# A change to a kernel

A Trainium2 kernel in raw Bass. Each change is traced through the code before it is run; then its result is given, and at the end why.

## The inputs

From the reference program:

~~~python
kernel_name = 'mk_gnn_preln_d2_gnn_r8_7c23f2'
~~~

The reference program's inputs, by name, type and shape:

~~~text
x: float32 [1250, 512]
src: int32 [20000]
dst: int32 [20000]
edge_attr_64: float32 [20000, 64]
L0_gnn_eps: float32 []
L0_gnn_W1: float32 [512, 1024]
L0_gnn_b1: float32 [1024]
L0_gnn_g1: float32 [1024]
L0_gnn_be1: float32 [1024]
L0_gnn_W2: float32 [1024, 512]
L0_gnn_b2: float32 [512]
L0_gnn_g2: float32 [512]
L0_gnn_be2: float32 [512]
L1_gnn_W1: float32 [1088, 512]
L1_gnn_b1: float32 [512]
L1_gnn_W2: float32 [512, 512]
L1_gnn_b2: float32 [512]
L1_gnn_W3: float32 [1024, 512]
L1_gnn_b3: float32 [512]
L1_gnn_W4: float32 [512, 512]
L1_gnn_b4: float32 [512]
L1_gnn_gamma: float32 [512]
L1_gnn_beta: float32 [512]
~~~

## The kernel

This version passes the check below. Parts that the changes do not touch are left out, as marked.

~~~python
from contextlib import ExitStack
import concourse.bass as bass
from concourse import mybir
ALU = mybir.AluOpType
ACT = mybir.ActivationFunctionType
F32 = mybir.dt.float32
F32R = mybir.dt.float32r
F16 = mybir.dt.float16
I16 = mybir.dt.int16
I32 = mybir.dt.int32
AX = mybir.AxisListType
P = 128
NODES, DIM, HID0, EDGE_DIM = 1250, 512, 1024, 64
EDGES = 20000
NT = -(-NODES // P)
NP = NT * P
KD = DIM // P
KH = HID0 // P
GROUP = 4
RING = 4
TILES = -(-EDGES // (GROUP * RING * P)) * GROUP * RING
GROUPS = TILES // GROUP
PAIRS = TILES // 2
R_LOW, R_EXTRA, R_NEXT, R_WRAP, R_MIN, R_MORE, R_MANY, R_WORDS = 0, 1, 2, 3, 4, 6, 8, 10
R_USED = 3
HALVES = 2
DW = 40
KEYS = NT * DW
# ... lines 29 to 38 left out
SLOT = 3
ASLOT = 3
# ... lines 41 to 55 left out
PW = 2 * P
EDGE_PAIRS = -(-EDGES // PW)
LAST = (EDGE_PAIRS - 1) // 2
EDGE_TILES = -(-EDGES // P)
# ... lines 60 to 65 stand in the diff
assert NODES <= NW <= NP
LN_EPS = BN_EPS = 1e-5
Z_MAX = 20.0
# ... lines 69 to 79 left out
def gnn_kernel(nc, x, src_cols, dst_cols, dst_rows, edge_attr_t, eps, cols, rows, w01, w02,
               w1, w2, w3, w4, out):
    ctx = ExitStack()
    with ctx:
        place = [nc.sbuf_base + (-nc.sbuf_base) % 64]
        def sb(name, shape, dt=F32, at=None):
            size = 2 if dt in (F16, I16) else 4
            for n in shape[1:]:
                size *= n
            if at is None:
                at = place[0]
                place[0] += size + (-size) % 32
            return nc.alloc_sbuf_tensor_at(name, shape, dt, offset=at), at + size + (-size) % 32
        X, _ = sb("x_nodes", [P, NT, DIM])
        h_at = place[0]
        H, agg_at = sb("h_nodes", [P, NT, DIM])
        AGG, _ = sb("agg_nodes", [P, NT, DIM])
        t1_at = place[0]
        T1, _ = sb("act_t", [P, KD, NP])
        h1t_at = place[0]
        H1T, _ = sb("hidden_t", [P, KH, NP])
        wa_at = place[0]
        WA, wb_at = sb("weights_a", [P, 2 * KD, DIM])
        WB, w2_at = sb("weights_b", [P, 2 * KD, DIM])
        WA0 = WA[:, :, :].rearrange("p (k h) n -> p k (h n)", k=KD)
        UPAIRS = KD // 2
        W2_HI, _ = sb("w2_hi", [P, KD, DIM], F32R)
        W2_LO, _ = sb("w2_lo", [P, KD, DIM], F32R)
        WE_HI, _ = sb("we_hi", [P, DIM], F32R)
        WE_LO, w2_end = sb("we_lo", [P, DIM], F32R)
        b2_at = place[0]
        B2_R, _ = sb("b2_parts", [P, DIM], F32R)
        ONES_R, _ = sb("ones", [P, P], F32R)
        rows_at = place[0]
        ROWS, _ = sb("rows", [P, 5, DIM])
        IDENT, _ = sb("ident", [P, P])
        SRC, _ = sb("src", [P, TILES], I32)
        DST, _ = sb("dst", [P, TILES], I32)
        REL_G, _ = sb("dst_in_group", [P, TILES])
        FROM_LOW, _ = sb("from_low", [P, GROUPS])
        BELOW_LOW, _ = sb("below_low", [P, GROUPS])
        RANGE, _ = sb("tile_range", [1, R_WORDS * GROUPS], I32)
        MIN_ROW, _ = sb("lowest_row", [1, HALVES * GROUPS], I32)
        ANY, _ = sb("any_more", [1, 2 * HALVES + 1], I32)
        ONEHOT, _ = sb("onehot", [P, 2, 2, P], F32R)
        XHOT_R, _ = sb("onehot_extra_r", [P, 2, P], F32R)
        COLS, _ = sb("cols", [P, NCOLS])
        STATS, _ = sb("stats", [P, NT, 12])
        BSTATS, _ = sb("bn_stats", [P, KH, 6 * BLOCKS])
        MV, _ = sb("bn_mean_var", [P, KH, 2])
        LN_MV, _ = sb("ln_mean_var", [P, NT, 2])
        NBIAS, _ = sb("ln_bias", [P, NT])
        RSTD, _ = sb("rstd", [P, NT])
        TMP, _ = sb("tmp", [P, 5, NT])
        SCALE, _ = sb("bn_scale", [P, KH])
        SHIFT, _ = sb("bn_shift", [P, KH])
        EPS1, _ = sb("eps1", [P, 1])
        CONST, _ = sb("consts", [P, 2])
        PLACE, _ = sb("partition", [P, 1])
        iota_at = place[0]
        IOTA, _ = sb("iota", [P, NP])
# ... lines 141 to 146 stand in the diff
        LOW2, at = sb("lowest_of_half", [GROUPS, HALVES], at=at)
        SPREAD, at = sb("lowest_on_diagonal", [GROUPS, GROUPS, HALVES], at=at)
        HIGH2, at = sb("highest_of_half", [GROUPS, HALVES], at=at)
        SPAN, at = sb("span", [GROUPS, HALVES], at=at)
        PASSED, at = sb("stretches_passed", [GROUPS, HALVES, MORE_MAX], at=at)
        NEG_DW, at = sb("minus_stretches", [P, MORE_MAX + 1], at=at)
# ... lines 153 to 157 left out
        NEG_TILE, at = sb("minus_tiles", [GROUPS, NT - 1], at=at)
        TILES_BELOW, at = sb("tiles_below", [GROUPS, 2, NT - 1], at=at)
        LOWS, at = sb("lowest_of_all", [GROUPS, HALVES * GROUPS], at=at)
        NEAR, at = sb("lowest_near", [GROUPS, 2, HALVES, HALVES * GROUPS], at=at)
        REACHED, at = sb("reached_by", [GROUPS, HALVES], at=at)
        RANGES_I, at = sb("ranges_int", [P, GROUPS, R_WORDS], I32, at=at)
        RANGES, at = sb("ranges", [P, GROUPS, R_WORDS], at=at)
        WINDOW, at = sb("in_window", [P, GROUPS], at=at)
        DSTF, at = sb("dst_f", [P, TILES], at=at)
        NEXT_G, at = sb("in_next_g", [P, TILES], at=at)
        SRC_I, at = sb("src_parts_int", [P, 2, TILES], I32, at=at)
        SRC_F, at = sb("src_parts", [P, 2, TILES], at=at)
        KEY, at = sb("key", [P, TILES], at=at)
        NEG_KEY, at = sb("minus_key", [P, TILES], at=at)
        NEG_LO, at = sb("minus_src_low", [P, TILES], at=at)
        WIDE_KEY, at = sb("wide_key", [P, TILES], at=at)
        REL_MIN, at = sb("dst_from_lowest", [P, TILES], at=at)
        assert at <= h1t_at
        LO_F, HI_F = SRC_F[:, 0, :], SRC_F[:, 1, :]
        COUNTS, at = sb("edge_counts", [P, NT, AW], I16, at=h1t_at)
        A_LO, at = sb("diagonal_lo", [P, ASLOT, P], F32R, at=at)
        LEFT_MAX, at = sb("left_max", [P, NT], at=at)
        FLAG, at = sb("row_has_left", [P, NT], F32R, at=at)
        AHEAD, at = sb("rows_ahead", [P, NT], F32R, at=at)
        SPARE_ROW, at = sb("spare_row", [P, NT], at=at)
        BELOW, at = sb("below", [P, P], F32R, at=at)
        assert at <= h1t_at + 4 * KH * NP
        KHOT, at = sb("key_onehot", [P, SLOT, MADE, KEYS], F16, at=wa_at)
        SHOT, at = sb("src_onehot", [P, SLOT, MADE, P], F16, at=at)
        ABS_D, at = sb("distances", [P, 2, KEYS + P], F16, at=at)
        HOTS_A, at = sb("both_onehots", [P, SLOT, KEYS + P], F16, at=at)
        XKHOT, at = sb("key_onehot_extra", [P, 2, KEYS], F16, at=at)
        XSHOT, at = sb("src_onehot_extra", [P, 2, P], F16, at=at)
        IOTA_H, at = sb("iota_half", [P, KEYS], F16, at=at)
        IOTA_K, at = sb("iota_wide_key", [P, NT, DW], at=at)
        assert at <= w2_end
        LEFT_I, _ = sb("digits_left_int", [P, NT, NP], I16, at=wa_at)
        LEFT, at = sb("digits_left", [P, NT, NP], F16, at=wa_at)
        SPARE_HOT, at = sb("spare_onehot", [P, NT, P], F32R, at=at)
        SPARE_HOT_H, at = sb("spare_onehot_half", [P, NT, P], F16, at=at)
        assert at <= w2_end
        A_HI, at = sb("counts_hi", [P, ASLOT, NP], F32R, at=wb_at)
        DIAG, at = sb("counts_diagonal", [P, 2, P], at=at)
        assert at <= w2_at
        H0_HI, _ = sb("h0_hi", [P, NT, DIM], F32R, at=agg_at)
        H0_LO, _ = sb("h0_lo", [P, NT, DIM], F32R, at=h_at)
        W2_RAW, WE_RAW = AGG[:, 0:KD, :], AGG[:, KD, :]
        W01_LO, _ = sb("w01_lo", [P, KD, HID0], F32R, at=wa_at)
        W01_HI, at = sb("w01_hi", [P, KD, HID0], F32R, at=w2_at)
        assert at <= w2_end
        W02_LO, _ = sb("w02_lo", [P, KH, DIM], F32R, at=wb_at)
        W02_HI, at = sb("w02_hi", [P, KH, DIM], F32R, at=agg_at)
        assert at <= t1_at
        Z0_HI, _ = sb("z0_t_hi", [P, KD, NP], F32R, at=t1_at)
# ... lines 212 to 215 left out
        H1_LO, _ = sb("hidden_lo", [P, KH, NP], F32R, at=h1t_at)
# ... lines 217 to 221 left out
        HT_HI, _ = sb("h_t_hi", [P, KD, NP], F32R, at=t1_at)
        HT_LO, _ = sb("h_t_lo", [P, KD, NP], F32R, at=h1t_at + 4 * KD * NP)
        W1_LO, _ = sb("w1_lo", [P, 2 * KD, DIM], F32R, at=wa_at)
        W1_HI, _ = sb("w1_hi", [P, 2 * KD, DIM], F32R, at=wb_at)
        PST, _ = sb("p_stage", [P, NT, DIM], at=h1t_at)
        EA, at = sb("mish1_work", [P, KD, PW], at=t1_at)
        EB, at = sb("mish2_work", [P, 2, DIM], at=at)
        HF, at = sb("h_full", [P, KD, PW], at=at)
        MSG, at = sb("message", [P, 2, DIM], at=at)
# ... lines 231 to 238 stand in the diff
        MSG_LO, at = sb("message_lo", [P, 2, DIM], F32R, at=at)
        assert at <= h1t_at + 4 * KH * NP
        EARLY_A, at = sb("mish1_work_early", [P, KD, PW], at=agg_at)
        EARLY_F, at = sb("h_full_early", [P, KD, PW], at=at)
        EARLY_HI, at = sb("h_hi_early", [P, KD, PW], F32R, at=at)
        EARLY_LO, at = sb("h_lo_early", [P, KD, PW], F32R, at=at)
# ... lines 245 to 272 left out
        def u_part(b, o, n=1):
            first = KD * b + o
            return (UP_0, UP_1, UP_2)[first // 6][:, first % 6:first % 6 + n, :]
        BANKS = ctx.enter_context(nc.psum_tensor("banks", [P, 8, 512], F32))
        Z1, SEG, Z2 = BANKS[:, 0:2, :], BANKS[:, 2:4, :], BANKS[:, 4:8, :]
        TR = BANKS[:, 0:4, :]
        Z1v = Z1[:, :, :].rearrange("p b (c e) -> p (b c) e", c=2)
        FINAL_SEG = BANKS[:, 0, :]
        FINAL_WORK, FINAL_MSG = EA[:, 0:2, :], HF[:, 0:2, :]
# ... lines 282 to 287 stand in the diff
        idx_in, small_in, w01_in, w02_in = (sem(n) for n in ("idx_in", "small_in", "w01_in", "w02_in"))
        x_in = [sem(f"x_in{g}") for g in range(LG)]
        split_in, w1_in, w3a_in, w3_in, w4_in = (sem(n) for n in ("split_in", "w1_in", "w3a_in", "w3_in", "w4_in"))
        w3a_hi, w3a_lo, up_moved, rows_used = (sem(n) for n in ("w3a_hi_made", "w3a_lo_made", "up_moved", "rows_used"))
        low_spread, low_sent, any_made, counts_zero = (sem(n) for n in
            ("low_spread", "low_sent", "any_made", "counts_zero"))
        range_out, range_in, ranges_in, range_ready, extremes_made, table_made, table_summed = (sem(n) for n in
            ("range_out", "range_in", "ranges_in", "range_ready", "extremes_made", "table_made", "table_summed"))
        pool_const, dve_const, dve_chain = (sem(n) for n in ("pool_const", "dve_const", "dve_chain"))
        var_ready, std_ready, h_ready = (sem(n) for n in ("var_ready", "std_ready", "h_ready"))
        src_ready, key_ready, src_hot, key_hot, hot_act, distance_made = (sem(n) for n in
            ("src_ready", "key_ready", "src_hot", "key_hot", "hot_act", "distance_made"))
        counted, counts_added, x_added, h0_hi, h0_lo = (sem(n) for n in
            ("counted", "counts_added", "x_added", "h0_hi", "h0_lo"))
        diag_made, a_raw, a_hi, a_lo, z0_part, spare_flags, spare_hot, spare_sent, dve_spare = (sem(n) for n in
            ("diagonal_made", "a_raw_hi_made", "a_hi_made", "a_lo_made", "z0_part", "spare_flags", "spare_hot", "spare_sent", "dve_spare"))
        norm_done, scale_ready, drow_in, r2_moved, rows_in = (sem(n) for n in
            ("norm_done", "scale_ready", "drow_in", "r2_moved", "rows_in"))
        gat1 = [sem(f"gathered1_{j}") for j in range(SLOTS)]
        hot_ready, seg_done, agg_done = sem("hot_ready"), sem("seg_done"), sem("agg_done")
        last_hots = sem("last_hots")
        xhot_ready, xseg_done, xagg_done = sem("xhot_ready"), sem("xseg_done"), sem("xagg_done")
        tr_done = sem("tr_done")
        w3_hi, w3_lo, ag_hi, ag_lo = (sem(n) for n in
            ("w3_hi_made", "w3_lo_made", "ag_hi_made", "ag_lo_made"))
        mm_done, mm_moved = sem("mm_done"), sem("mm_moved")
        bn_ready, bn_applied = sem("bn_ready"), sem("bn_applied")
        w01_hi, w01_lo, w02_hi, w02_lo, w1_hi, w1_lo = (sem(n) for n in
            ("w01_hi_made", "w01_lo_made", "w02_hi_made", "w02_lo_made", "w1_hi_made", "w1_lo_made"))
# ... lines 317 to 324 stand in the diff
        z2_done = sem("z2_done")
        b_exp, b_sq, b_ln, b_r, msg_full, msg_hi, msg_lo = (sem(n) for n in
            ("b_exp", "b_sq", "b_ln", "b_r", "msg_full", "msg_hi", "msg_lo"))
        u_bias, u_exp, u_cut, u_sq, u_ln, u_r, u_ready = (sem(n) for n in
            ("u_bias", "u_exp", "u_cut", "u_sq", "u_ln", "u_r", "u_ready"))
        w4_hi, w4_lo, u_hi, u_lo = (sem(n) for n in ("w4_hi_made", "w4_lo_made", "u_hi_made", "u_lo_made"))
        y_done, y_moved, gamma_done, log_var, rstd_ready = (sem(n) for n in
            ("y_done", "y_moved", "gamma_done", "log_var", "rstd_ready"))
        y_mean, y_shift, y_gamma = (sem(n) for n in ("y_mean_negated", "y_shift_made", "y_times_gamma"))
        out_ready, out_last, out_stored = (sem(n) for n in ("out_ready", "out_last", "out_stored"))
        block = ctx.enter_context(nc.Block())
        def range_words(row, word, n):
            return RANGE[0:1, bass.ds(R_WORDS * row + word, n)]
        def live(s):
            return not isinstance(s, int) or 0 <= s < EDGE_PAIRS
        def tiles(s):
            return min(2, EDGE_TILES - 2 * s) if isinstance(s, int) else 2
# ... lines 342 to 345 left out
        def after(s, first):
            return not isinstance(s, int) or s >= first
# ... lines 348 to 375 left out
        def _(sp):
# ... lines 377 to 389 left out
            for c in range(KD):
                sp.dma_start(WA0[:, c, :], w01[c * P:(c + 1) * P, :]).then_inc(w01_in, 16)
# ... lines 392 to 400 stand in the diff
                sp.dma_start(WE_RAW[EDGE_DIM * half:EDGE_DIM * (half + 1), :], w1[2 * DIM:, :]).then_inc(split_in, 16)
            for nt in range(NT):
                sp.wait_ge(mm_moved, FREE + MM_PQ + nt + 1)
# ... lines 404 to 428 stand in the diff
                n = min(P, NODES - nt * P)
                if nt < OUT_LAST:
# ... lines 431 to 436 left out
        def _(pool):
# ... lines 438 to 461 left out
            def table(ins):
                steps[0] += 1
                ins.then_inc(table_made, 1)
            def lowest_and_highest():
# ... lines 466 to 470 left out
                pairs = [GROUPS, HALVES, HALVES * GROUPS]
# ... lines 472 to 529 left out
            for done, part in enumerate((H0_HI, H0_LO)):
                for nt in range(NT):
                    if done:
                        pool.wait_ge(x_added, 16 * NT)
                        pool.wait_ge(h0_lo, NT)
                    nc.gpsimd.dma_start(X[:, nt, :], part[:, nt, :].bitcast(F32), accum_op=ALU.add).then_inc(x_added, 16)
            pool.wait_ge(x_added, 32 * NT)
            pool.wait_ge(w02_in, 16 * KD)
            for k in range(KH):
                nc.gpsimd.tensor_copy(W02_HI[:, k, :], WB[:, k, :]).then_inc(w02_hi, 1)
            for k in range(KH):
# ... lines 541 to 546 stand in the diff
                nc.gpsimd.tensor_tensor(W1_LO[:, k, :], WA[:, k, :], W1_HI[:, k, :].bitcast(F32), ALU.subtract).then_inc(w1_lo, 1)
            pool.wait_ge(idx_in, 32)
            def gather_p(s):
                j = s % SLOTS
                if s >= SLOTS:
                    pool.wait_ge(z1_done, s - SLOTS + 1)
                for k in range(tiles(s)):
                    nc.gpsimd.indirect_dma_start(
                        GP[:, 2 * j + k, :], None, p_tab[:, :],
                        bass.IndirectOffsetOnAxis(ap=SRC[:, 2 * s + k:2 * s + k + 1], axis=0)).then_inc(gat1[j], 16)
            def gather_q(s):
                j = s % SLOTS
                pool.wait_ge(gat1[j], 64 * (s // SLOTS) + 16 * tiles(s))
                for k in range(tiles(s)):
# ... lines 561 to 627 left out
        def _(pe):
# ... lines 629 to 637 left out
            def segment_sum(bank, hots, rows):
                for j, (hot, row) in enumerate(zip(hots, rows)):
                    mm = pe.matmul(bank, hot, row, start=(j == 0), stop=(j == len(hots) - 1))
# ... lines 641 to 649 left out
            def count_edges(bank, sources, keys, first=True, last=True):
                for j, (source, key) in enumerate(zip(sources, keys)):
                    mm = pe.matmul(BANKS[:, bank, 0:KEYS], source, key, start=(first and j == 0), stop=(last and j == len(keys) - 1))
# ... lines 653 to 687 left out
            with pe.If(any_more > 0):
# ... lines 689 to 695 left out
                for c in range(NT):
                    first, last = c == 0, c == NT - 1
# ... lines 698 to 704 left out
                    mm = pe.matmul(BANKS[:, 4, :], SPARE_HOT[:, c, :], H0_HI[:, c, :], start=first, stop=last)
# ... lines 706 to 718 left out
            for w, parts in enumerate(Z0_PARTS):
                for c in range(NT):
# ... lines 721 to 723 left out
                    high, low = A_HI[:, m % ASLOT, :], A_LO[:, m % ASLOT, :]
# ... lines 725 to 735 left out
                    for part in order:
# ... lines 737 to 741 left out
                        mm = z0_terms(w, c, part, high, H0_LO, False, True)
                    if c < NT - 1:
                        pe.wait_ge(a_lo, m + 1)
                        for part in parts:
                            if on_diagonal(c, part):
                                mm = z0_diagonal(c, part, low)
                    mm.then_inc(z0_part, 1)
            freed = []
            def fill(views, moved):
# ... lines 751 to 753 left out
                for i, view in enumerate(views):
                    mm = pe.transpose(TR[:, n % 4, i * P:(i + 1) * P], view, IDENT[:, :])
# ... lines 756 to 769 left out
            def product_t(base, weights, acts, kn, on, ready, count, between=None):
                def terms(k, o, b):
                    bank = Z2[:, bass.ds(b, 1), 0:BW].rearrange("p o n -> p (o n)")
                    nodes = bass.ds(b * BW, BW)
                    for n, (w, a) in enumerate(((0, 1), (1, 0), (0, 0))):
                        mm = pe.matmul(bank, weights[w][:, k, o * P:(o + 1) * P], acts[a](k)[:, nodes],
                                       start=(k == 0 and n == 0), stop=(k == kn - 1 and n == 2), skip_group_check=True)
                    return mm
                for k in range(kn):
                    pe.wait_ge(ready, count(k))
                    for b in range(BLOCKS):
                        if k == 0:
                            pe.wait_ge(mm_moved, base + b + 1)
                        mm = terms(k, 0, b)
                        if k == kn - 1:
                            mm.then_inc(mm_done, 1)
                for o in range(1, on):
                    for first, end in ((0, BLOCKS // 2), (BLOCKS // 2, BLOCKS)):
                        with pe.Fori(first, end) as b:
                            pe.wait_ge(mm_moved, base + BLOCKS * o + b + 1)
                            for k in range(kn):
                                mm = terms(k, o, b)
# ... lines 792 to 805 left out
            def pq(part, nt, moved, base):
# ... lines 807 to 809 left out
                for k in range(KD):
                    for a, w in ((HT_LO, W1_HI), (HT_HI, W1_LO), (HT_HI, W1_HI)):
                        mm = pe.matmul(Z2[:, 2 * part + nt % 2, :], a[:, k, nt * P:(nt + 1) * P], w[:, KD * part + k, :],
                                       start=(k == 0 and a is HT_LO), stop=(k == KD - 1 and a is HT_HI and w is W1_HI))
                mm.then_inc(mm_done, 1)
# ... lines 815 to 826 left out
            def u_terms(bank, high_w, low_w, high, low, o, b):
                nodes = slice(b * BW, (b + 1) * BW)
                for k in range(KD):
                    for n, (w, a) in enumerate(((high_w, low), (low_w, high), (high_w, high))):
# ... lines 831 to 837 stand in the diff
                        pe.wait_ge(h_full[b], s)
                    for c in (2 * b, 2 * b + 1):
                        for k in range(tiles(s)):
# ... lines 841 to 850 stand in the diff
                at, e = Z2[:, 2 * j + k, :], slice(k * P, (k + 1) * P)
                if k == 0:
                    if after(s, 2):
# ... lines 854 to 863 left out
                for c in range(KD):
                    mm = pe.matmul(at, h_low(s, j)[:, c, e], W2_HI[:, c, :], start=False, stop=(c == KD - 1))
                if k == tiles(s) - 1:
                    mm.then_inc(z2_done, 1)
            MSG_ROWS = [m[:, k, :] for k in range(2) for m in (MSG_HI, MSG_LO)]
            FINAL_ROWS = [m.rearrange("p c e -> p (c e)") for m in (FINAL_HI, FINAL_LO)]
            def segment1(s, j, last):
                final = isinstance(s, int) and s == FINAL
                if isinstance(s, int) and s >= FINAL - 2:
                    pe.wait_ge(h_full[1], EDGE_PAIRS)
# ... lines 874 to 877 left out
                bank, rows = (FINAL_SEG, FINAL_ROWS) if final else (SEG[:, 0, :], MSG_ROWS)
                for n, row in enumerate(rows):
                    hot = FINAL_HOT if final else ONEHOT[:, j, n // 2, :]
                    mm = pe.matmul(bank, hot, row, start=(j == 0 and n == 0), stop=(last and n == len(rows) - 1))
                mm.then_inc(seg_done, 1)
            def extras1(more_tiles, s):
# ... lines 884 to 895 stand in the diff
                    segment1(s - 4, j, j == 1 or isinstance(s, int) and s - 4 == EDGE_PAIRS - 1)
                if live(s - 1):
                    z2(s - 1, 1 - j, 0)
                if live(s - 4):
                    extras1(more_tiles, s - 4)
            pe.wait_ge(w3a_lo, KD)
            pe.wait_ge(mm_moved, FREE + MM_PQ + NT)
            for b in range(BLOCKS):
                for o in range(KD):
# ... lines 905 to 907 left out
                    if n >= 4:
                        pe.wait_ge(up_moved, n - 3)
# ... lines 910 to 924 stand in the diff
            pe.wait_ge(agg_done, SUMS1 + EDGE_GROUPS)
            def y_product(nt):
                if nt >= 4:
                    pe.wait_ge(y_moved, nt - 3)
                nodes = slice(nt * P, min((nt + 1) * P, NW))
                last_block = (nodes.stop - 1) // BW
                for k in range(KD):
                    if k % 2 == 0:
                        pe.wait_ge(u_lo, UPAIRS * last_block + k // 2 + 1)
                    for n, (u, w) in enumerate(((U_LO, W4_HI), (U_HI, W4_LO), (U_HI, W4_HI))):
                        mm = pe.matmul(BANKS[0:nodes.stop - nodes.start, nt % 4, :], u[:, k, nodes], w[:, k, :],
                                       start=(k == 0 and n == 0), stop=(k == KD - 1 and n == 2))
                mm.then_inc(y_done, 1)
# ... lines 938 to 961 left out
        def _(act):
# ... lines 963 to 1122 left out
            def exp2(s, j):
                act.wait_ge(z2_done, s + 1)
                if isinstance(s, int) and s == FINAL:
                    for h in range(2):
                        act.wait_ge(h_full[h], EDGE_PAIRS)
                elif after(s, 1):
# ... lines 1129 to 1134 left out
                act.wait_ge(b_sq, s + 1)
                nc.scalar.activation(z2_work(s), z2_work(s), ACT.Ln, bias=1.0, scale=SQ_BACK).then_inc(b_ln, 1)
# ... lines 1137 to 1148 stand in the diff
                    log1(s)
                if live(s - 2):
                    exp2(s - 2, j)
                if live(s):
                    inv1(s)
# ... lines 1154 to 1165 stand in the diff
                    n = KD * b + o
                    act.wait_ge(mm_done, MM_UP + n + 1)
# ... lines 1168 to 1170 left out
                    for s, first in enumerate(Z1_BEHIND):
                        if n == first:
                            exp1(s)
                        if n == first + 1:
                            sq1(s)
                        if n == first + 2:
# ... lines 1177 to 1189 stand in the diff
            def u_square(n):
                act.wait_ge(u_exp, n + 1)
# ... lines 1192 to 1235 left out
        def _(dve):
# ... lines 1237 to 1296 left out
            def add_sums(n, row, bank):
                next_tile = dve.snap(range_regs[n][R_NEXT], min_val=0, max_val=NT - 1)
                for nt, where in ((low_tile(n), FROM_LOW), (next_tile, BELOW_LOW)):
                    at = node_tile(nt)
                    ins = nc.vector.scalar_tensor_tensor(at, bank, where[:, bass.ds(row, 1)], at, ALU.mult, ALU.add)
                return ins
            def sums_extra(n, rel, tile, hots, bank, added):
                past = dve.snap(range_regs[n][R_EXTRA], min_val=0, max_val=NT - 1)
                with dve.If(past > 0):
                    low = low_tile(n)
# ... lines 1307 to 1382 left out
            def counts_more(n, half):
                past = dve.snap(range_regs[0][HALVES + half], min_val=0, max_val=MORE_MAX)
                with dve.If(past > 0):
                    low = dve.snap(range_regs[0][half], min_val=0, max_val=NP - 1)
                    with dve.Fori(0, past) as k:
                        dve.reg_mov(past_low, low + DW * k + DW)
                        first = dve.snap(past_low, min_val=0, max_val=NP - 1)
# ... lines 1390 to 1404 left out
            def add_half(n, half):
# ... lines 1406 to 1408 left out
                first = dve.snap(range_regs[g][half], min_val=0, max_val=NP - 1)
# ... lines 1410 to 1426 left out
            def spare_rows():
# ... lines 1428 to 1434 left out
                for n in range(MORE_AT, GROUPS):
                    load_stretch(n % SLOT, n)
                    dve.wait_ge(counted, n + 1)
                    for half in range(parts_of(n)):
                        first = dve.snap(range_regs[n % SLOT][half], min_val=0, max_val=NP - 1)
# ... lines 1440 to 1643 left out
            nc.vector.tensor_tensor(W2_LO[:, 0:2, :], W2_RAW[:, 0:2, :], W2_HI[:, 0:2, :].bitcast(F32), ALU.subtract).then_inc(dve_chain, 1)
            low_ht(6, 7)
            nc.vector.tensor_tensor(W2_LO[:, 2:4, :], W2_RAW[:, 2:4, :], W2_HI[:, 2:4, :].bitcast(F32), ALU.subtract).then_inc(dve_chain, 1)
            low_ht(7, 8)
            nc.vector.tensor_tensor(WE_LO[:, :], WE_RAW, WE_HI[:, :].bitcast(F32), ALU.subtract).then_inc(dve_chain, 1)
            low_ht(8, 9)
            nc.vector.tensor_tensor(B2_R[32:33, :], ROWS[32:33, ROW_B2, :], B2_R[32:33, :].bitcast(F32), ALU.subtract).then_inc(dve_chain, 1)
# ... lines 1651 to 1656 left out
                nc.vector.tensor_tensor(AGG[:, nt, :], Z2[:, 2 + nt % 2, :], ROWS[:, ROW_B1, :], ALU.add).then_inc(q_moved, 1)
            dve.wait_ge(w3a_lo, KD)
# ... lines 1659 to 1668 stand in the diff
                    dve.wait_ge(h_lo, s)
                at = (slice(2 * h, 2 * h + 2), slice(0, P * tiles(s)))
                nc.vector.scalar_tensor_tensor(h_full_of(s)[:, at[0], at[1]], z1_work(s)[:, at[0], at[1]], -0.5, Z1v[:, at[0], at[1]],
                                               ALU.add, ALU.mult).then_inc(h_full[h], 1)
            def hi1(s, j):
                for h in range(2):
                    dve.wait_ge(h_full[h], s + 1)
                if after(s, 2):
# ... lines 1677 to 1679 left out
                nc.vector.tensor_copy(h_high(s, j)[:, :, 0:P * tiles(s)], h_full_of(s)[:, :, 0:P * tiles(s)]).then_inc(h_hi, 1)
            def lo1(s, j):
                dve.wait_ge(h_hi, s + 1)
                nc.vector.tensor_tensor(h_low(s, j)[:, :, 0:P * tiles(s)], h_full_of(s)[:, :, 0:P * tiles(s)],
                                        h_high(s, j)[:, :, 0:P * tiles(s)].bitcast(F32), ALU.subtract).then_inc(h_lo, 1)
# ... lines 1685 to 1706 left out
            def sums1(s, group, last):
                if last:
                    add_group(s, 0, group, SEG[:, 0, :])
                    more_of(s, 0, group + 1)
                else:
                    more_of(s, 0, group)
            def edge_step(s, j, i):
                if live(s):
                    for h in range(2):
                        full1(s, h)
                if live(s - 3):
                    hi2(s - 3)
                if live(s):
                    hi1(s, j)
                if live(s - 3):
# ... lines 1722 to 1729 stand in the diff
                    lo1(s, j)
                if live(s - 3):
# ... lines 1732 to 1739 stand in the diff
            edge_step(3, 1, 1)
            with dve.Fori(2, LAST - 1) as i:
                for j in range(2):
                    edge_step(2 * i + j, j, i)
            for s in range(2 * (LAST - 1), FINAL + 1):
                edge_step(s, s % 2, s // 2)
# ... lines 1746 to 1751 left out
            dve.wait_ge(b_r, EDGE_PAIRS)
            dve.wait_ge(h_lo, EDGE_PAIRS)
            nc.vector.scalar_tensor_tensor(FINAL_MSG, FINAL_WORK, -0.5, z2_out(FINAL, 0), ALU.add, ALU.mult).then_inc(msg_full, 1)
            dve.wait_ge(msg_full, EDGE_PAIRS)
# ... lines 1756 to 1833 left out
def kernel(**inputs):
# ... lines 1835 to 1837 left out
    get = lambda name: np.asarray(inputs[name])
    x = np.zeros((NP, DIM), np.float32)
    x[:NODES] = get("x")
    src = np.zeros(TILES * P, np.int32)
    src[:EDGES] = get("src")
    dst = np.full(TILES * P, NP - 1, np.int32)
    dst[:EDGES] = get("dst")
    attr = np.zeros((TILES * P, EDGE_DIM), np.float32)
    attr[:EDGES] = get("edge_attr_64")
    attr = attr.reshape(PAIRS, PW, EDGE_DIM).transpose(0, 2, 1)
    columns = ["L0_gnn_b1", "L0_gnn_g1", "L0_gnn_be1", "L0_gnn_b2", "L0_gnn_g2", "L0_gnn_be2", "L1_gnn_b3"]
    rows = ["L1_gnn_b1", "L1_gnn_b2", "L1_gnn_beta", "L1_gnn_b4", "L1_gnn_gamma"]
    arrays = {
        "x": x,
        "src_cols": src.reshape(TILES, P).T,
        "dst_cols": dst.reshape(TILES, P).T,
        "dst_rows": dst.reshape(TILES, P),
        "edge_attr_t": np.concatenate([attr, attr], axis=1),
        "eps": get("L0_gnn_eps").reshape(1),
        "cols": np.concatenate([get(n).reshape(-1, P).T for n in columns], axis=1),
        "rows": np.stack([get(n) for n in rows]),
        "w01": get("L0_gnn_W1"), "w02": get("L0_gnn_W2"),
        "w1": get("L1_gnn_W1"), "w2": get("L1_gnn_W2"), "w3": get("L1_gnn_W3"), "w4": get("L1_gnn_W4"),
# ... lines 1861 to 1863 left out
    for name, a in arrays.items():
        a = np.ascontiguousarray(a)
        feeds[f"in_{name}"] = a
        args[name] = nc.dram_tensor(f"in_{name}", a.shape, mybir.dt.from_np(a.dtype), kind="ExternalInput").ap()
    args["out"] = nc.dram_tensor("out_x", (NODES, DIM), F32, kind="ExternalOutput").ap()
# ... lines 1869 to 1871 left out
~~~

## The check

Each version is built for the chip and then run in the instruction-level simulator with its race detector on. The run must end, and the outputs must be finite and agree with the reference within bounds. A version can fail by a data race, a semaphore race, a deadlock, NaN or inf, wrong values, a read of memory that it has not written, or a refusal by the build. The simulator fills memory that was never written with NaN and refuses most reads of bytes that still belong to an earlier tile.

## Change 1, to the kernel above

~~~diff
--- before.py
+++ after.py
@@ -60,6 +60,7 @@
 FINAL = EDGE_PAIRS - 1
 assert EDGE_TILES == 2 * FINAL + 1 and FINAL % 2 == 0
 SLOTS = 4
+ATTR_BREAK = 10
 BLOCKS = 4
 BW = -(-NODES // (2 * BLOCKS)) * 2
 NW = BLOCKS * BW
@@ -141,6 +142,8 @@
         XWORK_0, _ = sb("mish3_work_0", [P, 2, BW], at=iota_at)
         XWORK_1, _ = sb("mish3_work_1", [P, 2, BW], at=b2_at)
         XWORK = (XWORK_0[:, :, :], XWORK_1[:, :, :])
+        AT_RAW, _ = sb("edge_attr", [P, RING, PW])
+        AT_MADE, _ = sb("edge_attr_made", [P, RING, PW], F32R)
         assert place[0] <= nc.sbuf_usable_end
         DST_G, at = sb("dst_groups", [GROUPS, GROUP * P], I32, at=t1_at)
         RNG_G, at = sb("range_groups", [GROUPS, R_WORDS], I32, at=at)
@@ -231,8 +234,7 @@
         MSG_HI, at = sb("message_hi", [P, 2, DIM], F32R, at=at)
         assert at <= h1t_at
         GP, at = sb("gather_pq", [P, 2 * SLOTS, DIM], at=h1t_at)
-        AT_RAW, at = sb("edge_attr", [P, 2, PW], at=at)
-        AT_R, at = sb("edge_attr_parts", [P, 2, PW], F32R, at=at)
+        AT_R, at = sb("edge_attr_parts", [P, SLOTS, PW], F32R, at=at)
         assert at <= h1t_at + 4 * KD * NP
         H_HI, at = sb("h_hi", [P, 2, KD, PW], F32R, at=h1t_at + 4 * KD * NP)
         H_LO, at = sb("h_lo", [P, 2, KD, PW], F32R, at=at)
@@ -282,6 +284,7 @@
         FINAL_HI, FINAL_LO, FINAL_HOT = H_HI[:, 1, 0:2, :], H_LO[:, 1, 0:2, :], H_LO[:, 1, 2, 0:P]
         p_tab = nc.dram_tensor("p_table", [NP, DIM], F32)
         q_tab = nc.dram_tensor("q_table", [NP, DIM], F32)
+        at_tab = nc.dram_tensor("attr_parts", [EDGE_PAIRS, P, PW], F32)
         r_tab = nc.dram_tensor("range_table", [GROUPS, R_WORDS], I32)
         def sem(name):
             return ctx.enter_context(nc.semaphore(name))
@@ -317,8 +320,10 @@
         z0_hi, z0_lo, h1_hi, h1_lo, ht_hi, ht_lo = (sem(n) for n in
             ("z0_hi_made", "z0_lo_made", "h1_hi_made", "h1_lo_made", "ht_hi_made", "ht_lo_made"))
         q_moved, p_stored, q_stored = sem("q_moved"), sem("p_stored"), sem("q_stored")
-        attr_in = [sem(f"attr_in{j}") for j in range(2)]
-        attr_hi, attr_ready = sem("attr_hi"), sem("attr_ready")
+        attr_raw = [sem(f"attr_raw{j}") for j in range(RING)]
+        attr_stored = [sem(f"attr_stored{j}") for j in range(RING)]
+        attr_in = [sem(f"attr_in{j}") for j in range(SLOTS)]
+        attr_hi, attr_split = sem("attr_hi"), sem("attr_split")
         z1_done, a_exp, a_sq, a_ln, a_r, h_hi, h_lo = (sem(n) for n in
             ("z1_done", "a_exp", "a_sq", "a_ln", "a_r", "h_hi", "h_lo"))
         h_full = [sem(f"h_full_{h}") for h in range(2)]
@@ -392,9 +397,30 @@
             sp.wait_ge(z0_part, 2 * NT)
             for c in range(KD):
                 sp.dma_start(WB[:, 2 * c:2 * c + 2, :], w02[2 * c * P:2 * (c + 1) * P, :].rearrange("(k p) n -> p k n", p=P)).then_inc(w02_in, 16)
+            def one_pair(table, s):
+                return table[bass.ds(s, 1), :, :].rearrange("o p e -> (o p) e")
+            def load_raw(s, j):
+                sp.dma_start(AT_RAW[:, j, :], one_pair(edge_attr_t, s)).then_inc(attr_raw[j], 16)
+            def store_parts(s, j):
+                sp.wait_ge(attr_split, s + 1)
+                sp.dma_start(one_pair(at_tab, s), AT_MADE[:, j, :].bitcast(F32)).then_inc(attr_stored[j], 16)
+            for j in range(RING):
+                load_raw(j, j)
+            with sp.Fori(0, ATTR_BREAK) as i:
+                for j in range(RING):
+                    store_parts(RING * i + j, j)
+                    load_raw(RING * (i + 1) + j, j)
             sp.wait_ge(mm_done, MM_2)
             sp.dma_start(ROWS[:, :, :], rows.partition_broadcast(P)).then_inc(rows_in, 16)
             sp.dma_start(WA[:, :, :], w1[0:2 * DIM, :].rearrange("(k p) n -> p k n", p=P)).then_inc(w1_in, 16)
+            with sp.Fori(ATTR_BREAK, EDGE_PAIRS // RING - 1) as i:
+                for j in range(RING):
+                    store_parts(RING * i + j, j)
+                    load_raw(RING * (i + 1) + j, j)
+            for s in range(EDGE_PAIRS // RING * RING - RING, EDGE_PAIRS):
+                store_parts(s, s % RING)
+                if s + RING < EDGE_PAIRS:
+                    load_raw(s + RING, s % RING)
             sp.wait_ge(mm_done, MM_PQ)
             sp.dma_start(W2_RAW, w2.rearrange("(k p) n -> p k n", p=P)).then_inc(split_in, 16)
             for half in range(2):
@@ -404,25 +430,29 @@
                 sp.dma_start(p_tab[nt * P:(nt + 1) * P, :], PST[:, nt, :]).then_inc(p_stored, 16)
             sp.dma_start(WA[:, 0:KD, :], w3[0:DIM, :].rearrange("(k p) n -> p k n", p=P)).then_inc(w3a_in, 16)
             sp.wait_ge(p_stored, TABLE_STORED)
-            for j in range(2):
-                sp.dma_start(AT_RAW[:, j, :], edge_attr_t[j, :, :]).then_inc(attr_in[j], 16)
+            for j in range(RING):
+                sp.wait_ge(attr_stored[j], 16 * len(range(j, EDGE_PAIRS, RING)))
+            def attributes(s, j):
+                sp.dma_start(AT_R[:, j, :].bitcast(F32), one_pair(at_tab, s)).then_inc(attr_in[j], 16)
+            for s in range(SLOTS):
+                attributes(s, s)
             for nt in range(NT):
                 sp.wait_ge(q_moved, nt + 1)
                 sp.dma_start(q_tab[nt * P:(nt + 1) * P, :], AGG[:, nt, :]).then_inc(q_stored, 16)
-            def attributes(i, pairs=2):
-                for j in range(pairs):
-                    sp.wait_ge(attr_ready, 2 * i + j - 1)
-                    sp.dma_start(AT_RAW[:, j, :], edge_attr_t[bass.ds(2 * i + j, 1), :, :]
-                                 .rearrange("o p e -> (o p) e")).then_inc(attr_in[j], 16)
-            attributes(1)
+            def further_attributes(s, j):
+                sp.wait_ge(z1_done, s - SLOTS + 1)
+                attributes(s, j)
             sp.wait_ge(mm_done, MM_U)
-            with sp.Fori(2, 2 + KD) as i:
-                attributes(i)
-                sp.dma_start(WB[:, bass.ds(i - 2, 1), :].rearrange("p o n -> p (o n)"),
-                             w3[bass.ds(DIM + (i - 2) * P, P), :]).then_inc(w3_in, 16)
-            with sp.Fori(2 + KD, EDGE_PAIRS // 2) as i:
-                attributes(i)
-            attributes(EDGE_PAIRS // 2, EDGE_PAIRS % 2)
+            with sp.Fori(1, 1 + KD) as i:
+                for j in range(SLOTS):
+                    further_attributes(SLOTS * i + j, j)
+                sp.dma_start(WB[:, bass.ds(i - 1, 1), :].rearrange("p o n -> p (o n)"),
+                             w3[bass.ds(DIM + (i - 1) * P, P), :]).then_inc(w3_in, 16)
+            with sp.Fori(1 + KD, EDGE_PAIRS // SLOTS) as i:
+                for j in range(SLOTS):
+                    further_attributes(SLOTS * i + j, j)
+            for s in range(EDGE_PAIRS // SLOTS * SLOTS, EDGE_PAIRS):
+                further_attributes(s, s % SLOTS)
             sp.wait_ge(z1_done, FINAL)
             sp.dma_start(W4[:, :, :], w4.rearrange("(k p) n -> p k n", p=P)).then_inc(w4_in, 16)
             for nt in range(NT):
@@ -541,6 +571,17 @@
                 pool.wait_ge(w02_hi, k + 1)
                 nc.gpsimd.tensor_tensor(W02_LO[:, k, :], WB[:, k, :], W02_HI[:, k, :].bitcast(F32), ALU.subtract).then_inc(w02_lo, 1)
             nc.gpsimd.memset(T1[:, :, NW:NP], 0.0).then_inc(pool_const, 1)
+            def attr_parts(s):
+                j = s % RING
+                pool.wait_ge(attr_raw[j], 16 * (s // RING + 1))
+                if s >= RING:
+                    pool.wait_ge(attr_stored[j], 16 * (s // RING))
+                nc.gpsimd.tensor_copy(AT_MADE[:, j, :], AT_RAW[:, j, :]).then_inc(attr_hi, 1)
+                low = AT_MADE[EDGE_DIM:P, j, :]
+                pool.wait_ge(attr_hi, s + 1)
+                nc.gpsimd.tensor_tensor(low, AT_RAW[EDGE_DIM:P, j, :], low.bitcast(F32), ALU.subtract).then_inc(attr_split, 1)
+            for s in range(EDGE_PAIRS):
+                attr_parts(s)
             pool.wait_ge(bn_ready, KH + KD)
             for k in range(2 * KD):
                 pool.wait_ge(w1_hi, k + 1)
@@ -831,7 +872,7 @@
                         mm = pe.matmul(bank, w[:, k, o * P:(o + 1) * P], a[:, k, nodes],
                                        start=(k == 0 and n == 0), stop=(k == KD - 1 and n == 2))
                 mm.then_inc(mm_done, 1)
-            def z1(s, slot, j, gathered):
+            def z1(s, slot, gathered, loaded):
                 pe.wait_ge(gat1[slot], gathered)
                 for b in range(2):
                     if after(s, 1):
@@ -841,10 +882,11 @@
                             pe.matmul(Z1v[:, c, k * P:(k + 1) * P], GP[:, 2 * slot + k, c * P:(c + 1) * P],
                                       IDENT[:, :], is_transpose=True, skip_group_check=True,
                                       start=(c == 2 * b and k == 0), stop=False)
-                    pe.wait_ge(attr_ready, s + 1)
+                    if b == 0:
+                        pe.wait_ge(attr_in[slot], loaded)
                     for c in (2 * b, 2 * b + 1):
                         for w in (WE_HI, WE_LO):
-                            mm = pe.matmul(Z1v[:, c, 0:P * tiles(s)], w[:, c * P:(c + 1) * P], AT_R[:, j, 0:P * tiles(s)],
+                            mm = pe.matmul(Z1v[:, c, 0:P * tiles(s)], w[:, c * P:(c + 1) * P], AT_R[:, slot, 0:P * tiles(s)],
                                            skip_group_check=True, start=False, stop=(w is WE_LO and c == 2 * b + 1))
                 mm.then_inc(z1_done, 1)
             def z2(s, j, k):
@@ -884,12 +926,12 @@
                 final = isinstance(s, int) and s == FINAL
                 extra_tiles(more_tiles, SEG[:, 1, :], [XHOT_R[:, k, :] for k in range(tiles(s)) for _ in range(2)],
                             FINAL_ROWS if final else MSG_ROWS)
-            def edge_step(s, slot, gathered, group):
+            def edge_step(s, slot, gathered, loaded, group):
                 j = slot % 2
                 if live(s - 4):
                     more_tiles = load_extra(group)
                 if live(s):
-                    z1(s, slot, j, gathered)
+                    z1(s, slot, gathered, loaded)
                 if live(s - 2) and tiles(s - 2) == 2:
                     z2(s - 2, j, 1)
                 if live(s - 4):
@@ -910,15 +952,15 @@
                     u_terms(Z2[:, n % 4, 0:BW], W3A_HI, W3A_LO, HT_HI, HT_LO, o, b)
                     if n in Z1_BEHIND:
                         s = Z1_BEHIND.index(n)
-                        z1(s, s, s, 64)
+                        z1(s, s, 64, 16)
             z2(0, 0, 0)
             for s in range(2, SLOTS):
-                edge_step(s, s, 64, None)
+                edge_step(s, s, 64, 16, None)
             with pe.Fori(1, EDGE_PAIRS // SLOTS) as i:
                 for j in range(SLOTS):
-                    edge_step(SLOTS * i + j, j, 64 * (i + 1), 2 * i + (j - 4) // 2)
+                    edge_step(SLOTS * i + j, j, 64 * (i + 1), 16 * (i + 1), 2 * i + (j - 4) // 2)
             for s in range(EDGE_PAIRS - EDGE_PAIRS % SLOTS, EDGE_PAIRS + 4):
-                edge_step(s, s % SLOTS, 64 * (s // SLOTS) + 32 * tiles(s), (s - 4) // 2)
+                edge_step(s, s % SLOTS, 64 * (s // SLOTS) + 32 * tiles(s), 16 * (s // SLOTS + 1), (s - 4) // 2)
             idle_products(1, IDLE_AG)
             extra_sums = pe.snap(extras)
             pe.wait_ge(xagg_done, extra_sums)
@@ -1137,12 +1179,7 @@
             def inv2(s):
                 act.wait_ge(b_ln, s + 1)
                 nc.scalar.activation(z2_work(s), z2_work(s), ACT.Exp, scale=-1.0).then_inc(b_r, 1)
-            def attr_high(s, j, loaded):
-                act.wait_ge(attr_in[j], loaded)
-                if after(s, 2):
-                    act.wait_ge(z1_done, s - 1)
-                nc.scalar.copy(AT_R[:, j, :], AT_RAW[:, j, :]).then_inc(attr_hi, 1)
-            def edge_step(s, j, loaded):
+            def edge_step(s, j):
                 if live(s):
                     exp1(s)
                     sq1(s)
@@ -1154,12 +1191,8 @@
                 if live(s - 2):
                     sq2(s - 2)
                     log2(s - 2)
-                if live(s + 2):
-                    attr_high(s + 2, j, loaded)
                 if live(s - 2):
                     inv2(s - 2)
-            for j in range(2):
-                attr_high(j, j, 16)
             act.wait_ge(q_stored, TABLE_STORED)
             for b in range(BLOCKS):
                 for o in range(KD):
@@ -1177,13 +1210,11 @@
                             log1(s)
                         if n == first + 3:
                             inv1(s)
-                        if n == first + 4:
-                            attr_high(s + 2, s, 32)
             with act.Fori(1, LAST - 1) as i:
                 for j in range(2):
-                    edge_step(2 * i + j, j, 16 * (i + 2))
+                    edge_step(2 * i + j, j)
             for s in range(2 * (LAST - 1), EDGE_PAIRS + 2):
-                edge_step(s, s % 2, 16 * (s // 2 + 2))
+                edge_step(s, s % 2)
             def u_exponential(n):
                 act.wait_ge(u_cut, n + 1)
                 nc.scalar.activation(XWORK[n % UPAIRS], XWORK[n % UPAIRS], ACT.Exp).then_inc(u_exp, 1)
@@ -1659,10 +1690,6 @@
             for nt in range(NT):
                 nc.vector.tensor_tensor(X[:, nt, :], X[:, nt, :], ROWS[:, ROW_BETA, :], ALU.add).then_inc(rows_used, 1)
                 nc.vector.tensor_tensor(H[:, nt, :], H[:, nt, :], ROWS[:, ROW_B4, :], ALU.add).then_inc(rows_used, 1)
-            def attr_rest(s, j):
-                dve.wait_ge(attr_hi, s + 1)
-                low = AT_R[EDGE_DIM:P, j, :]
-                nc.vector.tensor_tensor(low, AT_RAW[EDGE_DIM:P, j, :], low.bitcast(F32), ALU.subtract).then_inc(attr_ready, 1)
             def full1(s, h):
                 dve.wait_ge(a_r, s + 1)
                 if after(s, 1):
@@ -1722,8 +1749,6 @@
                     lo2(s - 3)
                 if live(s - 2):
                     message(s - 2, j)
-                if live(s + 2):
-                    attr_rest(s + 2, j)
                 if live(s - 2):
                     hots1(s - 2, j)
                 if live(s):
@@ -1732,8 +1757,6 @@
                     sums1(s - 3, i - 2 + j, j == 0)
                 if live(s - 2) and j == 0:
                     load_range(0, i - 1)
-            for j in range(2):
-                attr_rest(j, j)
             dve.wait_ge(q_stored, TABLE_STORED)
             for s in range(3):
                 edge_step(s, s % 2, s // 2)
~~~

### Trace

1. The diff, hunk by hunk.
- Constant `ATTR_BREAK = 10`.
- New SBUF tensors `AT_RAW` and `AT_MADE` (F32R), [P, 4, 256], at `place[0]`.
- Old `AT_RAW` removed after `GP`; `AT_R` grows to 4 slots.
- New DRAM table `at_tab` [79, 128, 256] F32.
- Semaphores `attr_raw[4]`, `attr_stored[4]`, `attr_in[4]`, `attr_split`; `attr_ready` removed.
- SP: `load_raw` and `store_parts` for all pairs, in two `Fori` loops and a tail.
- SP: waits on `attr_stored`, loads `at_tab` into `AT_R[...].bitcast(F32)`, refills gated by `z1_done`; `w3` loads now follow every four pairs.
- POOL: `attr_parts(s)` for 79 pairs, placed before the `W1_LO` work.
- PE: `z1` waits `attr_in[slot]` and reads `AT_R[:, slot]`; `loaded` passed through `edge_step`.
- ACT: `attr_high` removed. DVE: `attr_rest` removed.

2. Numbers. EDGE_PAIRS = ceil(20000/256) = 79, EDGE_TILES = 157, FINAL = 78, LAST = 39, KD = 4, PAIRS = 80. `edge_attr_t` is [80, 128, 256], so pairs 0 to 78 are in bounds.

3. Space in the overlay. From `h1t_at`: `GP` takes 8·512·4 = 16384 bytes, `AT_R` 4·256·4 = 4096, total 20480. The limit is 4·KD·NP = 4·4·1280 = 20480, so the assert holds exactly. The old layout was also 16384 + 2048 + 2048.

4. Space at `place[0]`. Growth is 8192 bytes. Printed tensors: X, H, AGG, T1 81920; H1T 40960; WA, WB 32768; W2 pair 16384; WE pair 4096; B2_R 2048; ONES_R 512; ROWS 10240; IDENT 512; SRC, DST, REL_G 1920; FROM_LOW, BELOW_LOW 320; RANGE 1600; MIN_ROW 320; ANY 32; ONEHOT 2048; XHOT_R 1024; STATS 480; BSTATS 768; small ones about 670; IOTA 5120; COLS about 160 (NCOLS is left out). That is about 203,900, and about 212,100 with the growth. The Trainium skill, "SBUF — State Buffer", gives about 208 KiB usable, 212,992 bytes. The margin is under 1 KiB. `sbuf_base` and `sbuf_usable_end` are not printed, so this stays a risk and not a finding.

5. SP producer ring. Initial loads cover pairs 0 to 3. The first loop, i = 0..9, stores 0..39 and loads 4..43. The second loop, i = 10..17, stores 40..71 and loads 44..75. The tail, s = 72..78, stores each and loads 76, 77, 78. Every pair is loaded once and stored once. Can `load_raw(s+4, j)` overwrite `AT_RAW[:, j]` while POOL reads it? It is issued after `sp.wait_ge(attr_split, s + 1)`. The subtract that increments `attr_split` itself waited on `attr_hi ≥ s+1`, so both POOL reads of the slot are finished.

6. POOL `attr_parts`. For s = 5, j = 1, it waits `attr_raw[1] ≥ 32` and `attr_stored[1] ≥ 16`, the store of pair 1, before it rewrites `AT_MADE[:, 1]`. For s = 78, j = 2, the waits are 320 and 304, and slot 2 has 20 loads. One load per slot is in flight, because the next needs `attr_split`. Store s+4 needs POOL's s+4, which waited on store s, so no `attr_stored[j]` count is filled by two DMAs. The copy-then-subtract dependency is closed by `pool.wait_ge(attr_hi, s + 1)`. The subtract's operands all start at partition 64 and lie in SBUF. POOL already writes an F32R tensor in `tensor_copy(W02_HI...)`.

7. Deadlock around `ATTR_BREAK`. SP cannot pass the first loop until POOL has split pair 39. POOL reaches `attr_parts` after `w02_in` (issued earlier on SP) and `x_added`; neither printed wait needs a later SP instruction. POOL then runs to pair 43 and waits on `attr_raw[0]` for pair 44, loaded after `sp.wait_ge(mm_done, MM_2)`. Does `MM_2` need POOL's later work? `W02_HI`, `W02_LO` and the `T1` memset come before; `W1_LO` comes after, and it needs `w1_in`, issued after `MM_2`. SP's second loop needs only POOL's splits, and POOL's `W1_LO` follows them. No cycle forms on the printed lines.

8. The read of `at_tab`. The final waits are 16·20, 16·20, 16·20, 16·19 for j = 0..3, matching the store counts. Every store has landed before `attributes(0, 0)`.

9. First writes of `AT_R`. Its bytes are `h1t_at` + 16384..20480, inside `PST` (0..20480), which the `p_tab` stores read. `sp.wait_ge(p_stored, TABLE_STORED)` precedes the loads and closes that. `HT_LO` starts at +20480 and is untouched.

10. Refills against PE. `further_attributes(s, j)` waits `z1_done ≥ s−3`, meaning z1(s−4) has finished with the slot. The loops cover s = 4..19, 20..75 and the tail 76..78. PE waits 16 for s = 0..3, 16(i+1) in the loop, and 320 for s = 76..78, where slots 0..2 have 20 loads. Load s+4 waits for z1(s), which follows PE's wait, so the increment is ordered behind it. The wait stands only at b == 0, and the b == 1 matmuls follow on the same PE queue. The `w3` chunks still number four; the last is issued after `z1_done ≥ 16`. Their consumer is left out. For s = 79..82 `live(s)` is false and `loaded` is unused.

11. Waits removed. ACT loses `attr_in` and `z1_done ≥ s−1`; DVE loses `attr_hi`. Those guarded `AT_R` and `AT_RAW`, which neither engine touches now. PE loses `attr_ready`, which also implied progress of ACT and DVE. Its reuse of `Z1` is guarded by `pe.wait_ge(h_full[b], s)`, which remains. `exp1` is left out, so its own wait is not seen.

12. Who writes the matmul operand. `AT_R` is F32R and is the moving operand of `pe.matmul(Z1v[...], w[...], AT_R[:, slot, ...])`. Before the change ACT and DVE wrote it as F32R, rounding on the write. Now its only writer is `sp.dma_start(AT_R[:, j, :].bitcast(F32), one_pair(at_tab, s))`, an F32-to-F32 copy. The Trainium skill, "DMA: Bandwidth & Descriptors", states that a float32r destination always casts and so needs the GpSimd queue; the bitcast avoids that by naming the destination F32. The values are unchanged: the rounded high part on partitions 0..63 and the rounded remainder on 64..127 pass bit for bit through `at_tab`. The bytes are, however, produced under type F32 and consumed under F32R, with no rounding writer. Every other printed F32R operand (`W02_HI`, `W1_LO`, `WE_LO`, `h_high`) has an engine write in F32R as its producer, and on the printed lines `.bitcast(F32)` is otherwise used on reads only. The Trainium skill does not say whether the build checks this producer type.

13. Weighing. The semaphore counts, ring reuse and cross-engine order all close on quoted lines, and the values match the earlier version. Two build-time risks remain. The larger is the new F32-typed DMA write into an F32R matmul operand in step 12. The smaller is the sub-1 KiB space margin in step 4. Both would be met at build, before any simulation. The forecast is a refusal by the build, with a pass as the main alternative.

Verdict before the run: the build refuses it (chance of passing: 42 in 100).

### Result

The version failed with a data race.

~~~text
RaceCondition: Serialization hazard (Pool instruction with Q7 core 0 reading SBUF partitions 64-79 then Pool instruction with Q7 core 4 reading SBUF partitions 64-79): the earlier instruction is Pool instruction #167 and engine Pool is only synchronized with Pool instructions through #166 when the current instruction issues; two Q7 cores both reading, or both writing, the same 16 SBUF partitions at the same time can corrupt data and hang the Pool engine (seen on trn2 hardware). Make the Pool engine wait for the earlier instruction's completion before it issues the current one.
Earlier instruction:
I-831 :  PL TensorTensor wait:S[attr_hi]>=1 out=[dt.float32r@edge_attr_made_91_set+65536:[[1024, 64], [1, 256]]] in=[dt.float32@edge_attr_90_set+65536:[[1024, 64], [1, 256]], dt.float32@edge_attr_made_91_set+65536:[[1024, 64], [1, 256]]] op=AluOpType.subtract  update:S[attr_split]++1
Current instruction:
I-833 :  PL TensorCopy wait:S[attr_raw1]>=16 out=[dt.float32r@edge_attr_made_91_set+256:[[1024, 128], [1, 256]]] in=[dt.float32@edge_attr_90_set+256:[[1024, 128], [1, 256]]]  update:S[attr_hi]++1
~~~

## Trying a fix

The message names two reads of partitions 64-79. I-831 is the subtract of pair 0: its operands start at partition 64, so core 0 serves 64-79. I-833 is the copy of pair 1: it starts at partition 0, so core 4 serves them. I-833 waits only for `attr_raw1`, raised by a load. `attr_split`, the subtract's own count, is awaited on SP only, so Pool is synchronized through #166, the copy, and not #167. Step 6 closed copy to subtract but not subtract to the next copy. The new `attr_parts` lacks that wait, and the last subtract also meets `W1_LO`, which starts at partition 0, with no printed wait on it. A repair can make Pool wait for each subtract. A wait at the end of `attr_parts` covers both places.

~~~diff
--- before.py
+++ after.py
@@ -581,4 +581,5 @@
                 pool.wait_ge(attr_hi, s + 1)
                 nc.gpsimd.tensor_tensor(low, AT_RAW[EDGE_DIM:P, j, :], low.bitcast(F32), ALU.subtract).then_inc(attr_split, 1)
+                pool.wait_ge(attr_split, s + 1)
             for s in range(EDGE_PAIRS):
                 attr_parts(s)
~~~

Pair s raises `attr_split` to s + 1, which the same engine then awaits, so no cycle forms and the count is exact. Every Pool instruction after a subtract, the next copy or `W1_LO`, then issues after it completed. No space or data changes. What remains is a second fault later in the run, such as an order that the removed `attr_ready`, `attr_in` or `attr_hi` waits gave to left-out lines. That is possible, but a pass is more likely. Chance of passing: 82 in 100.

The patched version passed the check.

The run confirms that the added wait removes the reported hazard, and the check found no second fault; the patched version was not run on a chip. The wait cures the fault and keeps the whole change. It gives up only the overlap of a subtract with the next Pool instruction, which was the hazard. No run tested the wait before `W1_LO` alone, so the need for it there is not proven.

## Why change 1 failed

The deciding rule comes from the message: two Q7 cores must not read, or write, the same 16 partitions at the same time. The slots differ, 0 and 1, but the conflict is per partition and not per byte. The Trainium skill, "GPSIMD Engine Reference", agrees that consecutive Pool instructions are no barrier between cores. Before the change, DVE ran this subtract and ACT the copy, so no Q7 core took part. On trn2 such a meeting has been seen to corrupt data and hang the engine; whether it happens depends on timing.

The trace in hindsight. Step 6 noted "The subtract's operands all start at partition 64 and lie in SBUF" as a legality check. It did not compare that start with the next pair's copy, which uses another slot. From s = 4, `attr_stored[j]` covers the store of pair s−4, not subtract s−1. Step 13's weighing of counts, rings and "cross-engine order" left out order among Pool's own cores.

Step 12's suspicion, and with it step 13's forecast of a refusal, was wrong: the build accepted the kernel, and the patched version keeps `sp.dma_start(AT_R[:, j, :].bitcast(F32), ...)`. Step 4's margin also held, since the 8192 bytes of growth were built and run. The loop ranges and semaphore counts of steps 5, 6, 8 and 10 recount correctly.

To carry over. Where Pool works on a partition sub-range, for instance after work has moved there from DVE or ACT, compare the start partition and range of each operand with those of the other Pool instructions that may still be running, across loop trips too. Where two reads, or two writes, overlap in partitions with different starts, look for a wait by Pool on the earlier one's completion, or on something ordered after it, or an explicit Pool drain between them, even if the bytes differ and both only read.
